# A change to a kernel

A Trainium2 kernel in raw Bass. Each change is traced through the code before it is run; then its result is given, and at the end why.

## The inputs

From the reference program:

~~~python
kernel_name = 'mk_conv_seq_d2_conv_nchw128_4f1c5e'
~~~

The reference program's inputs, by name, type and shape:

~~~text
x: float32 [4, 128, 64, 64]
L0_conv_norm_w: float32 [128]
L0_conv_norm_b: float32 [128]
L0_conv_qkv_w: float32 [384, 128]
L0_conv_qkv_b: float32 [384]
L0_conv_proj_w: float32 [128, 128]
L0_conv_proj_b: float32 [128]
L1_conv_w1: float32 [128, 128, 3, 3]
L1_conv_g1: float32 [128]
L1_conv_b1: float32 [128]
L1_conv_w_off: float32 [18, 128, 3, 3]
L1_conv_b_off: float32 [18]
L1_conv_w2: float32 [128, 128, 3, 3]
L1_conv_g2: float32 [128]
L1_conv_b2: float32 [128]
~~~

## The kernel

This version passes the check below. Parts that the changes do not touch are left out, as marked.

~~~python
import math
import concourse.bass as bass
from concourse import mybir
from contextlib import ExitStack
F32 = mybir.dt.float32
F16 = mybir.dt.float16
I32 = mybir.dt.int32
ALU = mybir.AluOpType
ACT = mybir.ActivationFunctionType
AX = mybir.AxisListType
B, C, HH, WW = 4, 128, 64, 64
N = HH * WW
NG_SIZE = C // 32
EPS = 1e-5
NCH = N // 512
QT = N // 128
# ... lines 17 to 23 stand in the diff
TAPS = 9
NOFF = 2 * TAPS
OPEN = 64
TW = 4
GROUPS = B * N // 128
GPI = N // 128
HALF = 16
NHALF = GROUPS // HALF
WR = TW + 2 + 2 * 2
WC = 12
KW = WR * WC
# ... lines 35 to 38 left out
SLOTS = WW // TW + 2
# ... lines 40 to 46 left out
W_QKV, W_PROJ = 0, 3 * C
W_1 = W_PROJ + C
W_2 = W_1 + TAPS * C
W_OFF = W_2 + TAPS * C
W_MM = W_OFF + TAPS * NOFF
V_NW, V_NB, V_BQ, V_BK, V_BV, V_BP, V_G1, V_B1, V_G2, V_B2 = range(W_MM, W_MM + 10)
W_BOFF = W_MM + 10
W_ALL = W_BOFF + NOFF
# ... lines 55 to 64 left out
def build(nc, x, weights, consts, out):
    x1_dram = nc.dram_tensor("x1_scratch", [B, C, N], F32, kind="Internal").ap()
    xt_dram = nc.dram_tensor("xt_scratch", [ROWS * PITCH, 2 * C], F16, kind="Internal").ap()
    out = out.rearrange("b c h w -> b c (h w)")
    x = x.rearrange("b c h w -> b c (h w)")
    ctx = ExitStack()
    with ctx:
        def sem(name):
            return ctx.enter_context(nc.semaphore(name))
        def sb_in(scope, name, shape, dt):
            return scope.enter_context(nc.sbuf_tensor(name, shape, dt))
        WF = sb_in(ctx, "weights_f32", [128, W_ALL], F32)
        WH = sb_in(ctx, "weights_hi", [128, W_MM], F16)
        WL = sb_in(ctx, "weights_lo", [128, W_MM], F16)
        CN = sb_in(ctx, "constants", [128, K_ALL], F32)
# ... lines 80 to 88 stand in the diff
        HNh = sb_in(l0, "h_hi", [128, N], F16)
        HNl = sb_in(l0, "h_lo", [128, N], F16)
        Qh = sb_in(l0, "q_hi", [128, 2, N], F16)
        Ql = sb_in(l0, "q_lo", [128, 2, N], F16)
        Kh = sb_in(l0, "k_hi", [128, 2, N], F16)
        Kl = sb_in(l0, "k_lo", [128, 2, N], F16)
        Vh = sb_in(l0, "vT_hi", [128, 2, N // 128, VW], F16)
        Vl = sb_in(l0, "vT_lo", [128, 2, N // 128, 128], F16)
        P = sb_in(l0, "probs", [128, CPT, CH], F32)
        PHh = sb_in(l0, "probs_hi", [128, CPT, 512], F16)
        PHl = sb_in(l0, "probs_lo", [128, CPT, 512], F16)
        PDTh = sb_in(l0, "probsT_dma_hi", [128, CPT, 4, 128], F16)
        PDTl = sb_in(l0, "probsT_dma_lo", [128, CPT, 4, 128], F16)
# ... lines 102 to 108 stand in the diff
        NM = sb_in(l0, "neg_max", [128, 2, CPT], F32)
        NB = sb_in(l0, "exp_bias", [128, 2, CPT], F32)
        NMF = sb_in(l0, "neg_max_row", [128, 2, 1], F32)
        AL = sb_in(l0, "chunk_factor", [128, 2, CPT], F32)
        ST6 = sb_in(l0, "gn_stats", [128, NCH, 6], F32)
        l0.close()
        l1 = ExitStack()
        Y = sb_in(l1, "y1_then_z", [128, B, N], F32)
# ... lines 117 to 129 stand in the diff
        HX = sb_in(l1b, "row_hats", [128, 2, HALF, TAPS, WR], F32)
        HY = sb_in(l1b, "col_hats", [128, 2, HALF, TAPS, WC], F32)
        SS = sb_in(l1b, "interp", [128, 2, TAPS, KW], F32)
        STh = sb_in(l1b, "interpT_hi", [128, 2, 8, TAPS, 16], F16)
        STl = sb_in(l1b, "interpT_lo", [128, 2, 8, TAPS, 16], F16)
        SOh = sb_in(l1b, "sampled_hi", [128, 2, TAPS, 128], F16)
        SOl = sb_in(l1b, "sampled_lo", [128, 2, TAPS, 128], F16)
        l1b.close()
        l1c = ExitStack()
        FX = sb_in(l1c, "final", [128, 4 * B, N // 4], F32)
        l1c.close()
        l1.close()
        PS = ctx.enter_context(nc.psum_tensor("psum", [128, 8, 512], F32))
# ... lines 143 to 150 left out
        s_pz = sem("pool_cleared")
        s_x = sem("image_loaded")
        s_tr = [sem(f"probs_dma_transposed{i}") for i in range(CPT)]
        s_xr = [sem(f"residual_loaded{i}") for i in range(2)]
        s_xo = [sem(f"x1_stored{i}") for i in range(2)]
        s_xc = [sem(f"rows_loaded{i}") for i in range(4)]
        s_xs = [sem(f"xt_stored{i}") for i in range(2)]
        s_ld = [sem(f"windows_loaded{i}") for i in range(NBUF)]
        s_fx = [sem(f"final_loaded{i}") for i in range(B)]
        s_fo = sem("final_stored")
        names = dict(
            gn="gn_steps", gs="gn_stats_ready", gp="gn_product", rs="gn_rstd", h32="h_affine", hh="h_hi_ready", hl="h_lo_ready",
            qkv="qkv_product", evh="qkv_hi_ready", evl="qkv_lo_ready",
# ... lines 164 to 170 stand in the diff
            tt="interp_transposed", th="interpT_hi_ready", tl="interpT_lo_ready", mm="sampled",
            xh="sampled_hi_ready", xl="sampled_lo_ready", c2="conv2", z="z_added", dsh="shift_steps",
            l1="bn_steps", l1p="bn_rstd", fl="flag_product", fz="z_cleared", fr="final_sum", fa="final_relu")
        s = {k: sem(v) for k, v in names.items()}
        def after(eng, key, count):
            eng.wait_ge(s[key], count + OPEN)
        def stored(eng, slot_sem, n):
            eng.wait_ge(slot_sem, n * 16 + OPEN)
        def vec(i):
            return WF[:, i:i + 1]
        block = ctx.enter_context(nc.Block())
        @block.sync
        def _(sp):
            sp.dma_start(WF[:, :], weights).then_inc(s_w, 16)
# ... lines 185 to 187 left out
            def x1_store(g):
                b, t = divmod(g, QT)
                sp.wait_ge(s["x1"], g + 1 + OPEN)
                sp.dma_start(x1_dram[b, :, 128 * t:128 * t + 128], XO[:, t % 2, :]).then_inc(s_xo[t % 2], 16)
            for b in range(B):
                for t in range(QT):
                    T_ = b * QT + t
                    for j in range(CPT):
                        U = b * CPI + t * CPT + j
# ... lines 197 to 204 left out
                            sp.dma_start(XIN[:, :], x[nb]).then_inc(s_x, 16)
                        if j == 0:
                            sp.wait_ge(s["x1"], T_ - 1 + OPEN)
                            sp.dma_start(XR[:, t % 2, :], x[b, :, 128 * t:128 * t + 128]).then_inc(s_xr[t % 2], 16)
                        if j == 3 and T_ >= 2:
                            x1_store(T_ - 2)
            for t in (B * QT - 2, B * QT - 1):
# ... lines 212 to 223 stand in the diff
            sp.wait_ge(s_zf, 16 * 28)
            with sp.Fori(0, B) as b:
                for rb in range(NCH):
                    after(sp, "xe", b * NCH + (rb + 1))
                    for y in range(8):
                        slot = (b * IMG_ROWS + (GUARD + 8 * rb + y)) * PITCH + 1
                        dst = bass.AP(xt_dram.tensor, slot * (2 * C), [[2 * C, WW // TW], [SLOTS * 2 * C, TW], [1, 2 * C]])
                        sp.dma_start(dst, XS[64 * (y % 2):64 * (y % 2) + 64, rb % 2, y // 2, :]).then_inc(s_xs[rb % 2], 16)
            for i in range(2):
                stored(sp, s_xs[i], B * NCH * 4)
            after(sp, "l1", L1_FLAG)
# ... lines 235 to 239 left out
            with sp.Fori(0, ny) as iy:
                with sp.Fori(0, nx) as ix:
                    with sp.Fori(0, B) as b:
                        for i in range(HH // TW):
# ... lines 244 to 246 left out
                            for a in range(WC // TW):
                                src = bass.AP(xt_dram.tensor, (slot + a) * (2 * C),
                                              [[PITCH * 2 * C, WR], [SLOTS * 2 * C, TW], [1, WW // TW * 2 * C]])
                                sp.dma_start(XW[WR * TW * a:WR * TW * a + WR * TW, i % NBUF, :, :], src).then_inc(s_ld[i % NBUF], 16)
            for i in range(4 * B):
                if i == 0:
                    after(sp, "z", npass * GROUPS)
                sp.dma_start(FX[:, i, :], x1_dram[i // 4, :, 1024 * (i % 4):1024 * (i % 4) + 1024]).then_inc(s_fx[i // 4], 16)
            for i in range(4 * B):
                after(sp, "fa", i + 1)
                sp.dma_start(out[i // 4, :, 1024 * (i % 4):1024 * (i % 4) + 1024], FX[:, i, :]).then_inc(s_fo, 16)
            sp.wait_ge(s_fo, 4 * B * 16)
        @block.gpsimd
        def _(po):
            for k in s:
                po.sem_inc(s[k], OPEN)
# ... lines 263 to 274 stand in the diff
                if scores:
                    U = b * CPI + t * CPT + j
                    after(po, "ph", U + 1)
                    po.tensor_tensor(PHl[:, j, :], P[:, j, 0:512], PHh[:, j, :], ALU.subtract).then_inc(s["pl"], 1)
            def rstd(b):
                after(po, "gn", b * GN_STEPS + 6)
                po.tensor_tensor(SM[:, 8:9], SM[:, 7:8], SM[:, 0:1], ALU.pow).then_inc(s["rs"], 1)
# ... lines 282 to 295 stand in the diff
                after(po, "hA", (b + 1) * NCH)
                po.memset(Y[:, b, :], 0.0).then_inc(s["fz"], 1)
            after(po, "l1", L1_FLAG)
            npass = po.value_load(CNT[0:1, 0:1], min_val=1, max_val=PASSES)
            def distances(hid, q0, hb, which):
                if which == 0:
                    after(po, "pr", hid * HALF - HALF)
                    po.tensor_tensor(HX[:, hb, :, :, :],
                                     CN[:, K_JR:K_JC].rearrange("p (k j) -> p k j", k=TAPS)[:, None, :, :].to_broadcast([128, HALF, TAPS, WR]),
                                     OFF[:, bass.ds(q0, HALF), 0:TAPS][:, :, :, None].to_broadcast([128, HALF, TAPS, WR]),
                                     ALU.subtract).then_inc(s["hd"], 1)
                else:
                    po.tensor_tensor(HY[:, hb, :, :, :],
                                     CN[:, K_JC:K_LO].rearrange("p (k j) -> p k j", k=TAPS)[:, None, :, :].to_broadcast([128, HALF, TAPS, WC]),
                                     OFF[:, bass.ds(q0, HALF), TAPS:NOFF][:, :, :, None].to_broadcast([128, HALF, TAPS, WC]),
                                     ALU.subtract).then_inc(s["hd"], 1)
            def interp(q, hb, g):
                after(po, "tt", q * 3 - 3)
                for a in range(WC // TW):
                    last = po.tensor_tensor(SS[:, g % 2, :, WR * TW * a:WR * TW * a + WR * TW].rearrange("p k (j x) -> p k j x", j=WR),
                                            HX[:, hb, g, :, :, None].to_broadcast([128, TAPS, WR, TW]),
                                            HY[:, hb, g, :, None, TW * a:TW * a + TW].to_broadcast([128, TAPS, WR, TW]), ALU.mult)
                last.then_inc(s["pr"], 1)
            with po.Fori(0, npass) as n:
# ... lines 320 to 328 left out
                with po.Fori(0, NHALF // 2 - 1) as u:
# ... lines 330 to 333 left out
            after(po, "l1", L1_VAR2)
            po.tensor_tensor(SM[:, 22:23], SM[:, 21:22], SM[:, 0:1], ALU.pow).then_inc(s["l1p"], 1)
        @block.scalar
        def _(act):
            act.wait_ge(s_open, 1)
            act.wait_ge(s_set, 2)
            act.activation(WH[:, :], WF[:, 0:W_MM], ACT.Copy).then_inc(s_wh, 1)
            def unit(b, t, par, j, scores, late2, late4, final, phase):
                U = b * CPI + t * CPT + j
# ... lines 343 to 350 stand in the diff
                    after(act, "T", U - 1)
                    after(act, "av", U - 5)
                    act.activation(PTh[:, (j + 2) % 4, :, :].rearrange("p m q -> p (m q)"), PS[:, 4 + j % 2, :],
                                   ACT.Copy).then_inc(s["hi"], 1)
                if scores:
                    after(act, "nb", U + 1)
# ... lines 357 to 359 left out
                    act.activation(P[:, j, :], sc, ACT.Exp, bias=NB[:, par, j:j + 1]).then_inc(s["exp"], 1)
                    after(act, "exp", U + 1)
                    act.wait_ge(s_tr[j], T_ * 32 + OPEN)
                    act.activation(PHh[:, j, :], P[:, j, 0:512], ACT.Copy).then_inc(s["ph"], 1)
                    if j == 3:
                        after(act, "nm", T_ + 1)
                        after(act, "oc", U - 7)
                        act.activation(AL[:, par, :], NM[:, par, :], ACT.Exp, scale=-1.0, bias=NMF[:, par, :]).then_inc(s["al"], 1)
            def h_hi(b, c):
# ... lines 369 to 371 left out
                act.activation(HNh[:, 512 * c:512 * c + 512], XIN[:, 512 * c:512 * c + 512], ACT.Copy).then_inc(s["hh"], 1)
            for c in range(NCH):
                h_hi(0, c)
            def qkv_hi(b, c, kind, bank):
                after(act, "qkv", b * (3 * NCH) + (3 * c + kind + 1))
                if kind == 2:
                    act.activation(Vh[:, b % 2, 4 * c:4 * c + 4, 0:128], PS[:, bank, :].rearrange("p (m o) -> p m o", m=4),
                                   ACT.Copy).then_inc(s["evh"], 1)
                else:
                    dst = (Qh, Kh)[kind][:, b % 2, 512 * c:512 * c + 512]
                    bias = SM[:, 2:3] if kind == 0 else vec(V_BK)
                    act.activation(dst, PS[:, bank, :], ACT.Identity, bias=bias).then_inc(s["evh"], 1)
            for u in range(3 * NCH):
                qkv_hi(0, u // 3, u % 3, u % 8)
            def extra(b, t, j, phase):
                if phase == T_H and j == 1:
# ... lines 388 to 411 stand in the diff
                after(act, "xt", m + 1)
                act.wait_ge(s_xs[par], (m - par) * 64 + OPEN)
                src = PS[:, 4 + par, :].rearrange("p (t c) -> p t c", c=C)
                act.activation(XS[:, par, :, 0:C], src, ACT.Copy).then_inc(s["xth"], 1)
            def offset_rows(m, par):
                after(act, "of", m + 1)
                after(act, "ot", m - 1)
                for y in range(2):
                    band = slice(256 * y, 256 * y + 256)
                    dst = OE[0:2 * NOFF, par, band].rearrange("p (t r x) -> p t r x", r=TW, x=TW)
                    src = PS[0:2 * NOFF, par, band].rearrange("p (r t x) -> p t r x", r=TW, x=TW)
                    last = act.activation(dst, src, ACT.Copy)
                last.then_inc(s["oe"], 1)
            def offset_pixels(m, par):
                after(act, "ot", m + 1)
                src = PS[:, 2 + par, :].rearrange("p (t k) -> p t k", t=4)[:, :, 0:2 * NOFF]
                act.activation(OR[:, bass.ds(m * 4, 4), :], src, ACT.Copy).then_inc(s["ocp"], 1)
            def offset_image(b, rbs, first):
                for rb in rbs:
                    n = b * NCH + rb
                    if rb < NCH:
# ... lines 433 to 435 left out
                        act.activation(HT[:, rb % 4, :], ys, ACT.Relu, scale=SM[:, 13:14], bias=SM[:, 15:16]).then_inc(s["hA"], 1)
# ... lines 437 to 450 left out
            def interp_hi(q, g, i):
# ... lines 452 to 455 left out
                dst = STh[0:KW, g % 2, :, 3 * i:3 * i + 3, :].rearrange("p t k x -> p k t x")
                act.activation(dst, src, ACT.Copy).then_inc(s["th"], 1)
            def sampled(q, g, i):
# ... lines 459 to 463 left out
                dst = SOh[:, g % 2, :, 16 * t0:16 * (t0 + nt)].rearrange("p k (t x) -> p t k x", x=16)
                act.activation(dst, src, ACT.Copy).then_inc(s["xh"], 1)
            with act.Fori(0, npass) as n:
                def hats(hid, hb, step):
                    shift = SM[:, 32 + step % 2:33 + step % 2]
                    dst = (HX, HY)[step % 2][:, hb, :, :, :]
                    if step < 2:
                        after(act, "hd", hid * 2 + (step + 1))
                        act.activation(dst, dst, ACT.Abs, bias=shift).then_inc(s["hb"], 1)
                    else:
                        after(act, "hb", hid * 2 + (step - 1))
                        act.activation(dst, dst, ACT.Relu, scale=-1.0, bias=1.0).then_inc(s["hx"], 1)
# ... lines 476 to 486 left out
                act.activation(SM[:, 32:34], CN[:, bass.ds((n + first_pass) * 2 + K_SH, 2)], ACT.Copy).then_inc(s["sh"], 1)
# ... lines 488 to 497 left out
            after(act, "l1", L1_AB2)
# ... lines 499 to 502 left out
        def _(ve):
            step = [0]
            def link(ins):
                step[0] += 1
                ins.then_inc(s_set, 1)
                ve.wait_ge(s_set, step[0])
            ve.wait_ge(s_open, 1)
            ve.wait_ge(s_w, 16)
            link(ve.tensor_scalar(WF[:, 0:C], WF[:, 0:C], float(C) ** -0.5, None, ALU.mult))
            ve.wait_ge(s_bp, 2)
            link(ve.tensor_copy(WF[:, 2 * C:3 * C], PS[:, 6, 0:C]))
# ... lines 514 to 520 stand in the diff
            link(ve.tensor_copy(OW1[:, :, NOFF:2 * NOFF], ol))
            link(ve.tensor_copy(OW2[:, :, 0:NOFF], oh))
# ... lines 523 to 529 stand in the diff
                U = b * CPI + t * CPT + j
                T_ = b * QT + t
                if scores:
                    after(ve, "S", U + 1)
                    sc = PS[:, 2 * (j % 2):2 * (j % 2) + 2, :].rearrange("p a n -> p (a n)")
                    ve.tensor_reduce(NM[:, par, j:j + 1], sc, AX.X, ALU.max, negate=True).then_inc(s["mx"], 1)
                    after(ve, "mx", U + 1)
                    ve.tensor_scalar(NB[:, par, j:j + 1], NM[:, par, j:j + 1], PSHIFT, None, ALU.add).then_inc(s["nb"], 1)
                    if j == 3:
                        ve.tensor_reduce(NMF[:, par, :], NM[:, par, :], AX.X, ALU.min).then_inc(s["nm"], 1)
                if phase == T_QKV and j in QKV_STEP:
                    qkv_lo(b + 1, t - T_QKV, QKV_STEP[j], 4 + (j + 1) % 2)
                if late2:
                    after(ve, "hi", U - 1)
                    k = (j + 2) % 4
                    ve.tensor_tensor(PTl[:, k, :, :].rearrange("p m q -> p (m q)"), PS[:, 4 + j % 2, :],
                                     PTh[:, k, :, :].rearrange("p m q -> p (m q)"), ALU.subtract).then_inc(s["lo"], 1)
# ... lines 547 to 550 left out
            def values_add(b, U, T_, par, j):
# ... lines 552 to 554 left out
                if j == 0:
                    after(ve, "al", T_ + 1)
                    after(ve, "on", T_ - 1)
                    ve.tensor_scalar(acc, src, AL[:, par, 0:1], None, ALU.mult).then_inc(s["oc"], 1)
                else:
                    after(ve, "oc", U)
                    ve.scalar_tensor_tensor(acc, src, AL[:, par, j:j + 1], acc, ALU.mult, ALU.add).then_inc(s["oc"], 1)
                if j == 3:
                    after(ve, "oc", U + 1)
                    ve.reciprocal(RC[:, par, :], ACC[:, par, 128:129]).then_inc(s["rc"], 1)
            def x1_out(T_, b, t, par):
                after(ve, "ft", T_ + 1)
                ve.wait_ge(s_xr[par], (T_ - par) * 8 + 16)
                stored_half = (T_ - par) * 8 + OPEN
                ve.wait_ge(s_xo[par], stored_half)
                ve.scalar_tensor_tensor(XO[:, par, :], PS[:, 4, 0:128], SM[:, 3:4], XR[:, par, :],
                                        ALU.add, ALU.add).then_inc(s["x1"], 1)
# ... lines 572 to 577 left out
            def gn_chunk(b, c):
                ve.wait_ge(s_x, b * 16 + 16)
                st = ST6[:, bass.ds(c, 1), :].rearrange("p a n -> p (a n)")
                ve.bn_stats(st, XIN[:, bass.ds(c * 512, 512)]).then_inc(s["gs"], 1)
            def gn_channel(b):
# ... lines 583 to 590 left out
                ve.scalar_tensor_tensor(SM[:, 5:6], SM[:, 4:5], SM[:, 4:5], SM[:, 5:6], ALU.mult, ALU.add).then_inc(s["gn"], 1)
            def gn_group(b, gbank):
# ... lines 593 to 596 left out
                ve.scalar_tensor_tensor(SM[:, 6:7], SM[:, 9:10], SM[:, 9:10], SM[:, 10:11], ALU.mult, ALU.subtract).then_inc(s["gn"], 1)
                after(ve, "gn", g0 + 5)
                ve.tensor_scalar(SM[:, 7:8], SM[:, 6:7], -1.0, EPS, ALU.mult, ALU.add).then_inc(s["gn"], 1)
            def gn_affine(b):
                g0 = b * GN_STEPS
                after(ve, "rs", b + 1)
                ve.tensor_tensor(SM[:, 16:17], SM[:, 8:9], vec(V_NW), ALU.mult).then_inc(s["gn"], 1)
                after(ve, "gn", g0 + 7)
                ve.tensor_tensor(SM[:, 17:18], SM[:, 9:10], SM[:, 16:17], ALU.mult).then_inc(s["gn"], 1)
                after(ve, "gn", g0 + 8)
                ve.tensor_tensor(SM[:, 18:19], vec(V_NB), SM[:, 17:18], ALU.subtract).then_inc(s["gn"], 1)
                after(ve, "gn", g0 + 9)
            def h_affine(b, c):
                xc = XIN[:, 512 * c:512 * c + 512]
                ve.tensor_scalar(xc, xc, SM[:, 16:17], SM[:, 18:19], ALU.mult, ALU.add).then_inc(s["h32"], 1)
            def h_lo(b, c):
                after(ve, "hh", b * NCH + (c + 1))
                sl = slice(512 * c, 512 * c + 512)
                ve.tensor_tensor(HNl[:, sl], XIN[:, sl], HNh[:, sl], ALU.subtract).then_inc(s["hl"], 1)
# ... lines 616 to 625 left out
            def qkv_lo(b, c, kind, bank):
                after(ve, "evh", b * (3 * NCH) + (3 * c + kind + 1))
                if kind == 2:
                    ve.tensor_tensor(Vl[:, b % 2, 4 * c:4 * c + 4, :], PS[:, bank, :].rearrange("p (m o) -> p m o", m=4),
                                     Vh[:, b % 2, 4 * c:4 * c + 4, 0:128], ALU.subtract).then_inc(s["evl"], 1)
                else:
                    hi, lo = ((Qh, Ql), (Kh, Kl))[kind]
                    sl = slice(512 * c, 512 * c + 512)
                    bias = SM[:, 2:3] if kind == 0 else vec(V_BK)
                    ve.scalar_tensor_tensor(lo[:, b % 2, sl], PS[:, bank, :], bias, hi[:, b % 2, sl],
                                            ALU.add, ALU.subtract).then_inc(s["evl"], 1)
            for u in range(3 * NCH):
                qkv_lo(0, u // 3, u % 3, u % 8)
            def extra(b, t, j, phase):
                if phase == T_STATS and j == 0:
                    gn_chunk(b + 1, t - T_STATS)
                if phase == T_GROUP and j == 0:
                    gn_channel(b + 1)
                if phase == T_GROUP and j == 1:
                    gn_group(b + 1, 4)
                if phase == T_GROUP and j == 2:
                    gn_affine(b + 1)
                if phase == T_H and j == 1:
                    h_affine(b + 1, t - T_H)
# ... lines 650 to 673 stand in the diff
                ins.then_inc(s["l1"], 1)
                after(ve, "l1", lstep[0])
            def norm(var_at, v0, gam, bet, sem_n):
                l1(ve.bn_aggr(SM[:, v0:v0 + 2], BS[:, :, :].rearrange("p a b -> p (a b)")))
                l1(ve.tensor_scalar(SM[:, v0 + 1:v0 + 2], SM[:, v0 + 1:v0 + 2], EPS, None, ALU.add))
                assert lstep[0] == var_at
                after(ve, "l1p", sem_n)
                l1(ve.tensor_tensor(SM[:, v0 + 3:v0 + 4], SM[:, v0 + 2:v0 + 3], gam, ALU.mult))
                l1(ve.tensor_tensor(SM[:, v0 + 4:v0 + 5], SM[:, v0:v0 + 1], SM[:, v0 + 3:v0 + 4], ALU.mult))
                l1(ve.tensor_tensor(SM[:, v0 + 5:v0 + 6], bet, SM[:, v0 + 4:v0 + 5], ALU.subtract))
            after(ve, "bs", B * NCH)
            norm(L1_VAR1, 10, vec(V_G1), vec(V_B1), 1)
            assert lstep[0] == L1_AB1
            def offset_finish(b):
                f0 = b * FIN
                od = OFF[:, bass.ds(b * GPI, GPI), :]
                oa = OR[:, bass.ds(b * GPI, GPI), 0:NOFF]
                ob = OR[:, bass.ds(b * GPI, GPI), NOFF:2 * NOFF]
                after(ve, "ocp", b * NCH + NCH)
                ve.tensor_tensor(od, oa, ob, ALU.add).then_inc(s["fin"], 1)
                after(ve, "fin", f0 + 1)
                ve.tensor_tensor(od, od, boff, ALU.add).then_inc(s["fin"], 1)
                after(ve, "fin", f0 + 2)
                ve.tensor_tensor(od, od, low, ALU.max).then_inc(s["fin"], 1)
                after(ve, "fin", f0 + 3)
                ve.tensor_tensor(od, od, HIGH[:, :, :], ALU.min).then_inc(s["fin"], 1)
                after(ve, "fin", f0 + 4)
                ve.tensor_reduce(SM[:, bass.ds(b + 48, 1)], od, AX.XY, ALU.max, apply_absolute_value=True).then_inc(s["fin"], 1)
            def h1_split(b, rbs, first):
                for rb in rbs:
                    n = b * NCH + rb
                    if rb < NCH:
# ... lines 706 to 709 left out
                        ve.tensor_copy(PDh[w], ht).then_inc(s["dsh"], 1)
                        after(ve, "dsh", n + 1)
                        ve.tensor_tensor(PDl[w], ht, PDh[w], ALU.subtract).then_inc(s["hp"], 1)
                    if rb >= 2 or not first:
# ... lines 714 to 716 left out
                        ve.tensor_tensor(xs[:, :, C:2 * C], src, xs[:, :, 0:C], ALU.subtract).then_inc(s["xe"], 1)
# ... lines 718 to 735 left out
            def interp_lo(q, g, i):
# ... lines 737 to 740 left out
                ve.tensor_tensor(lo, src, hi, ALU.subtract).then_inc(s["tl"], 1)
            def sampled_lo(q, g, i):
# ... lines 743 to 747 left out
                ve.tensor_tensor(lo, src, hi, ALU.subtract).then_inc(s["xl"], 1)
            def z_add(q, h, g):
# ... lines 750 to 753 left out
                ve.tensor_tensor(yz, src, yz, ALU.add).then_inc(s["z"], 1)
            with ve.Fori(0, npass) as n:
                def z_stats(h, c):
                    after(ve, "z", n * GROUPS + h * HALF + (4 * c + 4))
                    bs = BS[:, bass.ds(h * 4 + c, 1), :].rearrange("p a n -> p (a n)")
                    ve.bn_stats(bs, yflat[:, bass.ds(h * (HALF * 128) + c * 512, 512)]).then_inc(s["bs"], 1)
# ... lines 760 to 784 left out
            for i in range(4 * B):
                ve.wait_ge(s_fx[i // 4], 64)
                ve.scalar_tensor_tensor(FX[:, i, :], Y[:, i // 4, 1024 * (i % 4):1024 * (i % 4) + 1024], SM[:, 23:24],
                                        FX[:, i, :], ALU.mult, ALU.add).then_inc(s["fr"], 1)
        @block.tensor
        def _(pe):
            def three(dst, lh, ll, rh, rl, start, stop):
                pe.matmul(dst, lh, rh, start=start, stop=False)
                pe.matmul(dst, lh, rl, start=False, stop=False)
                return pe.matmul(dst, ll, rh, start=False, stop=stop)
# ... lines 795 to 797 left out
            pe.matmul(PS[:, 7, 0:1], WF[:, W_PROJ:W_PROJ + C], vec(V_BV), start=True, stop=True).then_inc(s_bp, 1)
            pe.matmul(PS[:, 6, 0:C], WF[:, 2 * C:3 * C], WF[:, W_PROJ:W_PROJ + C], start=True, stop=True).then_inc(s_bp, 1)
            pe.wait_ge(s_ws, 1)
            def scores_of(b, U, t, j):
# ... lines 802 to 804 left out
                for e in range(2):
                    ks = slice(CH * j + 512 * e, CH * j + 512 * e + 512)
                    last = three(PS[:, 2 * (j % 2) + e, :], Qh[:, p, qs], Ql[:, p, qs], Kh[:, p, ks], Kl[:, p, ks], True, True)
                last.then_inc(s["S"], 1)
            def transposes(U, j, bank):
                after(pe, "exp", U + 1)
                after(pe, "lo", U - 1)
                for m in range(4):
                    last = pe.transpose(PS[:, bank, 128 * m:128 * m + 128], P[:, j, 512 + 128 * m:512 + 128 * m + 128], ident)
                last.then_inc(s["T"], 1)
            def values(p, U, T_, j):
                pe.wait_ge(s_tr[j], T_ * 32 + (32 + OPEN))
                after(pe, "oc", U - 1)
                for m in range(8):
# ... lines 819 to 823 left out
                    dst = PS[:, 6 + j % 2, 0:129]
                    pe.matmul(dst, th, Vh[:, p, v, 0:129], start=m == 0, stop=False)
                    pe.matmul(dst[:, 0:128], th, Vl[:, p, v, :], start=False, stop=False)
                    last = pe.matmul(dst, tl, Vh[:, p, v, 0:129], start=False, stop=m == 7)
                last.then_inc(s["av"], 1)
            def unit(b, t, par, j, scores, late2, late4, final, phase):
                U = b * CPI + t * CPT + j
                T_ = b * QT + t
                if scores:
                    if phase == 0 and j == 0:
                        after(pe, "evl", (b + 1) * (3 * NCH))
                    scores_of(b, U, t, j)
                if phase == T_QKV and j in QKV_STEP:
                    after(pe, "lo", U - 2)
                    qkv(b + 1, t - T_QKV, QKV_STEP[j], 4 + (j + 1) % 2)
                if late2:
                    if j == 2:
                        after(pe, "x1", T_ - 1)
                    if phase == T_QKV and (j in (1, 3) or t > T_QKV and j == 0):
                        after(pe, "evl", (b + 1) * (3 * NCH) + 3 * (t - T_QKV) + (j + 1) // 2)
                    if phase == T_REST and j == 0:
                        after(pe, "evl", (b + 2) * (3 * NCH))
                    transposes(U - 2, (j + 2) % 4, 4 + j % 2)
                if late4:
                    values((b + 1) % 2 if phase == 0 else b % 2, U - 4, T_ - 1, j)
                if final and j == 1:
# ... lines 850 to 856 stand in the diff
            def qkv(b, c, kind, bank):
                if kind == 0:
                    after(pe, "hl", b * NCH + (c + 1))
                cs = slice(512 * c, 512 * c + 512)
                if kind < 2:
                    w = slice(kind * C, kind * C + C)
                    last = three(PS[:, bank, :], WH[:, w], WL[:, w], HNh[:, cs], HNl[:, cs], True, True)
                else:
                    w = slice(2 * C, 3 * C)
                    for i in range(4):
                        m = slice(512 * c + 128 * i, 512 * c + 128 * i + 128)
                        last = three(PS[:, bank, 128 * i:128 * i + 128], HNh[:, m], HNl[:, m], WH[:, w], WL[:, w], True, True)
                last.then_inc(s["qkv"], 1)
# ... lines 870 to 873 left out
                    after(pe, "evl", u - 7)
                qkv(0, u // 3, u % 3, u % 8)
            def extra(b, t, j, phase):
                if phase == T_GROUP and j == 1:
                    after(pe, "x1", b * QT + (t - 1))
                    group_means(b + 1, 4)
# ... lines 880 to 895 stand in the diff
            def offset_image(b, rbs, first):
                for rb in rbs:
                    n = b * NCH + rb
                    if rb < NCH:
                        after(pe, "hA", n + 1)
                        after(pe, "xe", n - 1)
                        for t in range(4):
                            tt = slice(128 * t, 128 * t + 128)
                            last = pe.transpose(PS[:, 4 + rb % 2, tt], HT[:, rb % 4, tt], ident)
                        last.then_inc(s["xt"], 1)
                        after(pe, "hp", b * NCH + min(rb + 2, NCH))
                        after(pe, "oe", n - 1)
                        dst = PS[0:2 * NOFF, rb % 2, :].rearrange("p (r w) -> p r w", w=WW)
                        for k in range(TAPS):
                            dx, dy = divmod(k, 3)
                            win = (slice(None), slice(8 * rb + dx, 8 * rb + dx + 8), slice(dy, dy + WW))
                            pe.matmul(dst, OW1[:, k, :], PDh[win], start=k == 0, stop=False)
                            last = pe.matmul(dst, OW2[:, k, :], PDl[win], start=False, stop=k == TAPS - 1)
                        last.then_inc(s["of"], 1)
                    if rb >= 2 or not first:
                        after(pe, "oe", n - 1)
                        after(pe, "ocp", n - 3)
                        for t in range(4):
                            tt = slice(128 * t, 128 * t + 128)
                            last = pe.transpose(PS[:, 2 + rb % 2, tt], OE[:, rb % 2, tt], ident)
                        last.then_inc(s["ot"], 1)
# ... lines 922 to 926 left out
            pe.transpose(PS[0:1, 6, 0:128], SM[:, 28:29], ident).then_inc(s["fl"], 1)
# ... lines 928 to 930 left out
            def interp_transposes(q, g):
                after(pe, "pr", q + 1)
                for i in range(3):
                    after(pe, "tl", q * 3 + (i - 2))
                    for k in range(3):
                        last = pe.transpose(PS[0:KW, i, 128 * k:128 * k + 128], SS[:, g % 2, 3 * i + k, :], ident)
                    last.then_inc(s["tt"], 1)
            def sample(q, g, i):
# ... lines 939 to 942 left out
                for t in range(t0, t0 + nt):
# ... lines 944 to 946 left out
                    last = three(PS[:, 3 + i, 144 * (t - t0):144 * (t - t0) + 144], xw[:, 0:C], xw[:, C:2 * C], sh, sl, True, True)
                last.then_inc(s["mm"], 1)
            def conv2(q, g, dx):
# ... lines 950 to 952 left out
                for k in range(3 * dx, 3 * dx + 3):
                    w = slice(W_2 + k * C, W_2 + k * C + C)
                    last = three(PS[:, 6 + g % 2, 0:128], WH[:, w], WL[:, w], SOh[:, g % 2, k, :], SOl[:, g % 2, k, :], k == 0, k == TAPS - 1)
                if dx == 2:
                    last.then_inc(s["c2"], 1)
# ... lines 958 to 976 left out
def schedule(eng, unit, extra):
    def tile(b, t, par, phase):
        for j in range(CPT):
            first, past = b == 0 and phase == 0, phase is None
# ... lines 981 to 1007 left out
def kernel(**inputs):
# ... lines 1009 to 1024 left out
    dx, dy = np.arange(TAPS) // 3, np.arange(TAPS) % 3
# ... lines 1026 to 1044 left out
~~~

## The check

Each version is built for the chip and then run in the instruction-level simulator with its race detector on. The run must end, and the outputs must be finite and agree with the reference within bounds. A version can fail by a data race, a semaphore race, a deadlock, NaN or inf, wrong values, a read of memory that it has not written, or a refusal by the build. The simulator fills memory that was never written with NaN and refuses most reads of bytes that still belong to an earlier tile. The race detector takes semaphore waits and drains, with what follows from them, as order. Queue order serves between TensorE's matmuls and transposes, except in the row-tile case below; on another engine it does not order a compute instruction's write after an earlier compute instruction's read, whatever the distance. It also counts as data races, when nothing orders them, two engines on one PSUM bank and 32-partition quadrant, reads included; two matmuls from different row tiles of one tiling mode into one bank and quadrant; and two Pool instructions in which different Q7 cores both read or both write the same 16 partitions, the cores being counted from each operand's start partition. A wait on an engine's compute instruction covers its earlier compute instructions. Most reads of SBUF or PSUM bytes last written under another tensor's name are refused, padding included.

## Change 1, to the kernel above

~~~diff
--- before.py
+++ after.py
@@ -17,7 +17,7 @@
 CH = 1024
 CPT = N // CH
 CPI = QT * CPT
-VW = 132
+VW = 130
 T_STATS, T_GROUP, T_H, T_QKV, T_REST = 2, 10, 12, 20, 28
 QKV_STEP = {0: 0, 2: 1, 3: 2}
 PSHIFT = 14.0 * math.log(2.0)
@@ -80,9 +80,9 @@
         OW1 = sb_in(ctx, "offset_w_hi_lo", [128, TAPS, 2 * NOFF], F16)
         OW2 = sb_in(ctx, "offset_w_hi_zero", [128, TAPS, 2 * NOFF], F16)
         SM = sb_in(ctx, "small", [128, 64], F32)
-        ZT = sb_in(ctx, "zeros_f16", [128, 768], F16)
         CNT = sb_in(ctx, "pass_counts", [1, 6], I32)
-        HIGH = sb_in(ctx, "offset_high", [128, GPI, NOFF], F32)
+        WGh = sb_in(ctx, "conv1_w_hi", [128, 3, 3, C], F16)
+        WGl = sb_in(ctx, "conv1_w_lo", [128, 3, 3, C], F16)
         ident = CN[:, K_ID:K_ID + 128]
         l0 = ExitStack()
         XIN = sb_in(l0, "x_image", [128, N], F32)
@@ -102,7 +102,7 @@
         PTh = sb_in(l0, "probsT_hi", [128, CPT, 4, 128], F16)
         PTl = sb_in(l0, "probsT_lo", [128, CPT, 4, 128], F16)
         ACC = sb_in(l0, "values_sum", [128, 2, VW], F32)
-        ON = sb_in(l0, "attn_rows", [128, 2, 128], F32)
+        ON = sb_in(l0, "attn_rows", [128, 128], F32)
         RC = sb_in(l0, "sum_inverse", [128, 2, 1], F32)
         XR = sb_in(l0, "x_residual", [128, 2, 128], F32)
         XO = sb_in(l0, "x1_out", [128, 2, 128], F32)
@@ -117,13 +117,24 @@
         OFF = sb_in(l1, "offsets", [128, B * 32, NOFF], F32)
         BS = sb_in(l1, "bn_stats", [128, B * NCH, 6], F32)
         XS = sb_in(l1, "xt_stage", [128, 2, 4, 2 * C], F16)
+        ZT = sb_in(l1, "zeros_f16", [128, 768], F16)
+        HIGH = sb_in(l1, "offset_high", [128, GPI, NOFF], F32)
         l1a = ExitStack()
-        XC = sb_in(l1a, "x1_rows", [128, 4, 512], F32)
         PDh = sb_in(l1a, "padded_hi", [128, HH + 2, WW + 2], F16)
         PDl = sb_in(l1a, "padded_lo", [128, HH + 2, WW + 2], F16)
-        HT = sb_in(l1a, "h1_rows", [128, 4, 512], F32)
-        OE = sb_in(l1a, "offset_rows", [128, 2, 512], F32)
-        OR = sb_in(l1a, "offset_parts", [128, B * 32, 2 * NOFF], F32)
+        l1d = ExitStack()
+        HT = sb_in(l1d, "h1_rows", [128, 4, 512], F32)
+        OE = sb_in(l1d, "offset_rows", [128, 2, 512], F32)
+        OR = sb_in(l1d, "offset_parts", [128, B * 32, 2 * NOFF], F32)
+        l1d.close()
+        l1e = ExitStack()
+        XC = sb_in(l1e, "x1_rows", [128, 4, 8, WW + 2], F32)
+        VF = sb_in(l1e, "conv1_in", [128, 2, 4, 8, WW // 2], F32)
+        VH = sb_in(l1e, "conv1_in_hi", [128, 4, HH + 2, WW // 2], F16)
+        VL = sb_in(l1e, "conv1_in_lo", [128, 4, HH + 2, WW // 2], F16)
+        S1 = sb_in(l1e, "conv1_copy", [128, 2, 256], F32)
+        EO = sb_in(l1e, "conv1_pair", [128, 2, 2, 256], F32)
+        l1e.close()
         l1a.close()
         l1b = ExitStack()
         XW = sb_in(l1b, "xt_windows", [128, NBUF, WW // TW, 2 * C], F16)
@@ -164,7 +175,8 @@
             S="scores", mx="chunk_max", nb="exp_bias_ready", exp="chunk_exp", nm="row_max", al="factor_ready", ph="probs_hi_ready", pl="probs_lo_ready",
             T="probs_transposed", hi="probsT_hi_ready", lo="probsT_lo_ready",
             av="values", oc="values_added", rc="sum_inverse_ready", on="attn_rows_ready", ft="attn_transposed", x1="x1_ready",
-            chi="rows_hi_ready", clo="rows_lo_ready", cv="conv1", ye="y1_ready", bs="y1_stats",
+            wg="conv1_w_steps", vf="conv1_in_ready", chi="conv1_in_hi_ready", clo="conv1_in_lo_ready", cv="conv1", m1="conv1_copied",
+            eo="conv1_pair_ready", ye="y1_ready", bs="y1_stats",
             hA="h1_ready", hp="h1_split", of="offset_conv", oe="offset_rows_ready", ot="offset_transposed",
             ocp="offset_copied", xt="h1_transposed", xth="h1T_hi_ready", xe="h1T_ready",
             hd="distances", hb="distances_abs", hx="hats_ready", pr="interp_ready", fin="offset_steps", sh="pass_shift",
@@ -212,12 +224,13 @@
                 x1_store(t)
             for par in range(2):
                 sp.wait_ge(s_xo[par], B * QT // 2 * 16 + OPEN)
-            sp.wait_ge(s_pz, 1)
+            sp.wait_ge(s_pz, 5)
             zeros = xt_dram.rearrange("(p a b) c -> p a (b c)", p=128, b=3)
             with sp.Fori(0, B) as b:
                 for rb in range(NCH):
-                    after(sp, "clo", b * NCH + (rb - 3))
-                    sp.dma_start(XC[:, rb % 4, :], x1_dram[b, :, 512 * rb:512 * rb + 512]).then_inc(s_xc[rb % 4], 16)
+                    after(sp, "vf", b * NCH + (rb - 3))
+                    rows = x1_dram[b, :, 512 * rb:512 * rb + 512].rearrange("c (r w) -> c r w", w=WW)
+                    sp.dma_start(XC[:, rb % 4, :, 1:WW + 1], rows).then_inc(s_xc[rb % 4], 16)
                     if rb < 7:
                         zs = bass.ds(b * (ZREP // 4) + rb * (ZREP // 28), ZREP // 28)
                         sp.dma_start(zeros[:, zs, :], ZT[:, None, :].to_broadcast([128, ZREP // 28, 768])).then_inc(s_zf, 16)
@@ -263,12 +276,11 @@
             for k in s_xo + s_xs + s_tr:
                 po.sem_inc(k, OPEN)
             po.sem_inc(s_open, 1)
-            po.memset(ZT[:, :], 0.0).then_inc(s_pz, 1)
             po.memset(OW2[:, :, :], 0.0).then_inc(s_pz, 1)
             po.memset(SM[:, 0:1], -0.5).then_inc(s_pz, 1)
             po.memset(SM[:, 1:2], 1.0).then_inc(s_pz, 1)
             po.memset(Vh[:, :, :, 128:129], 1.0).then_inc(s_pz, 1)
-            po.wait_ge(s_pz, 5)
+            po.wait_ge(s_pz, 4)
             after(po, "gn", 6)
             po.tensor_tensor(SM[:, 8:9], SM[:, 7:8], SM[:, 0:1], ALU.pow).then_inc(s["rs"], 1)
             def unit(b, t, par, j, scores, late2, late4, final, phase):
@@ -282,14 +294,58 @@
             def extra(b, t, j, phase):
                 if phase == T_GROUP and j == 1:
                     rstd(b + 1)
+                if b == 0 and phase == T_H:
+                    conv1_weights((t - T_H) * CPT + j)
+            def conv1_weights(k):
+                g = WF[:, W_1:W_2].rearrange("p (d y c) -> p d y c", d=3, y=3)
+                new = WF[:, W_2:W_2 + TAPS * C].rearrange("p (n d c) -> p n d c", n=3, d=3)
+                half = WF[:, 0:3 * C].rearrange("p (d c) -> p d c", d=3)
+                after(po, "wg", k)
+                if k == 0:
+                    op = po.tensor_scalar(new[:, 0], g[:, :, 2], -1.0, None, ALU.mult)
+                elif k == 1:
+                    op = po.tensor_tensor(half, g[:, :, 0], g[:, :, 2], ALU.add)
+                elif k == 2:
+                    op = po.tensor_scalar(half, half, 0.5, None, ALU.mult)
+                elif k == 3:
+                    op = po.tensor_scalar(g[:, :, 1], g[:, :, 1], 0.5, None, ALU.mult)
+                elif k == 4:
+                    op = po.tensor_tensor(new[:, 1], half, g[:, :, 1], ALU.add)
+                elif k == 5:
+                    op = po.tensor_tensor(new[:, 2], half, g[:, :, 1], ALU.subtract)
+                elif k < 9:
+                    op = po.tensor_scalar(WGh[:, k - 6], new[:, k - 6], 1.0, None, ALU.mult)
+                elif k < 12:
+                    op = po.tensor_tensor(WGl[:, k - 9], new[:, k - 9], WGh[:, k - 9], ALU.subtract)
+                if k < 12:
+                    op.then_inc(s["wg"], 1)
             schedule(po, unit, extra)
             after(po, "x1", B * QT)
             po.memset(OE[:, :, :], 0.0)
+            po.memset(ZT[:, :], 0.0).then_inc(s_pz, 1)
+            for t in (VH, VL):
+                po.memset(t[:, :, 0, :], 0.0)
+                po.memset(t[:, :, HH + 1, :], 0.0).then_inc(s_pz, 1)
+            po.memset(XC[:, :, :, 0:1], 0.0)
+            po.memset(XC[:, :, :, WW + 1:WW + 2], 0.0).then_inc(s_pz, 1)
             for t in (PDh, PDl):
                 po.memset(t[:, 0, :], 0.0)
                 po.memset(t[:, HH + 1, :], 0.0)
                 po.memset(t[:, 1:HH + 1, 0:1], 0.0)
                 po.memset(t[:, 1:HH + 1, WW + 1:WW + 2], 0.0).then_inc(s_pz, 1)
+            po.wait_ge(s_pz, 10)
+            def conv1_in(b, rb):
+                n = b * NCH + rb
+                po.wait_ge(s_xc[rb % 4], (b * 2 + (rb // 4 + 1)) * 16)
+                after(po, "clo", n - 1)
+                xc = XC[:, rb % 4, :, :]
+                ends = [xc[:, :, k:k + WW].rearrange("p r (i e) -> p e r i", e=2) for k in (0, 1, 2)]
+                po.tensor_tensor(VF[:, rb % 2, 0:2, :, :], ends[0], ends[2], ALU.subtract)
+                po.tensor_tensor(VF[:, rb % 2, 2, :, :], ends[1][:, 0], ends[1][:, 1], ALU.add)
+                po.tensor_tensor(VF[:, rb % 2, 3, :, :], ends[1][:, 1], ends[1][:, 0], ALU.subtract).then_inc(s["vf"], 1)
+            with po.Fori(0, B) as b:
+                for rb in range(NCH):
+                    conv1_in(b, rb)
             after(po, "l1", L1_VAR1)
             po.tensor_tensor(SM[:, 12:13], SM[:, 11:12], SM[:, 0:1], ALU.pow).then_inc(s["l1p"], 1)
             for b in range(B):
@@ -343,8 +399,8 @@
                 T_ = b * QT + t
                 if final and j == 0:
                     after(act, "rc", T_ - 1)
-                    after(act, "ft", T_ - 3)
-                    act.activation(ON[:, par, :], ACC[:, par, 0:128], ACT.Copy, scale=RC[:, par, :]).then_inc(s["on"], 1)
+                    after(act, "ft", T_ - 2)
+                    act.activation(ON[:, :], ACC[:, par, 0:128], ACT.Copy, scale=RC[:, par, :]).then_inc(s["on"], 1)
                 if phase == T_QKV and j in QKV_STEP:
                     qkv_hi(b + 1, t - T_QKV, QKV_STEP[j], 4 + (j + 1) % 2)
                 if late2:
@@ -388,24 +444,26 @@
                     h_hi(b + 1, t - T_H)
             schedule(act, unit, extra)
             after(act, "x1", B * QT)
-            act.wait_ge(s_pz, 7)
-            def conv1_out(m, bank):
+            act.wait_ge(s_pz, 10)
+            def conv1_hi(b, rb):
+                n = b * NCH + rb
+                after(act, "vf", n + 1)
+                after(act, "cv", b * NCH + (min(rb + 2, NCH) - NCH))
+                act.activation(VH[:, :, 1 + 8 * rb:9 + 8 * rb, :], VF[:, rb % 2, :, :, :], ACT.Copy).then_inc(s["chi"], 1)
+            def conv1_copy(m, rb):
                 after(act, "cv", m + 1)
-                act.activation(Y[:, :, :].rearrange("p b n -> p (b n)")[:, bass.ds(m * 512, 512)], PS[:, bank, :],
-                               ACT.Copy).then_inc(s["ye"], 1)
+                after(act, "eo", 2 * m - 2)
+                act.activation(S1[:, rb % 2, :], PS[:, 2 * (rb % 4) + 1, 0:256], ACT.Copy).then_inc(s["m1"], 1)
             def conv1_image(b, first):
                 for rb in range(NCH):
-                    act.wait_ge(s_xc[rb % 4], (b * 2 + (rb // 4 + 1)) * 16)
-                    after(act, "cv", b * NCH + (min(rb + 2, NCH) - NCH))
-                    act.activation(PDh[:, 1 + 8 * rb:9 + 8 * rb, 1:WW + 1],
-                                   XC[:, rb % 4, :].rearrange("p (r w) -> p r w", w=WW), ACT.Copy).then_inc(s["chi"], 1)
+                    conv1_hi(b, rb)
                     if rb >= 2 or not first:
-                        conv1_out(b * NCH + (rb - 2), (rb - 2) % 4)
+                        conv1_copy(b * NCH + (rb - 2), (rb - 2) % NCH)
             conv1_image(0, True)
             with act.Fori(1, B) as b:
                 conv1_image(b, False)
             for m in (B * NCH - 2, B * NCH - 1):
-                conv1_out(m, m % 4)
+                conv1_copy(m, m % NCH)
             after(act, "l1", L1_AB1)
             after(act, "ye", B * NCH)
             def h1_staged(m, par):
@@ -514,7 +572,7 @@
             link(ve.tensor_scalar(SM[:, 2:3], vec(V_BQ), float(C) ** -0.5, None, ALU.mult))
             ve.wait_ge(s_wh, 1)
             link(ve.tensor_tensor(WL[:, :], WF[:, 0:W_MM], WH[:, :], ALU.subtract))
-            ve.wait_ge(s_pz, 4)
+            ve.wait_ge(s_pz, 3)
             oh = WH[:, W_OFF:W_MM].rearrange("p (k o) -> p k o", k=TAPS)
             ol = WL[:, W_OFF:W_MM].rearrange("p (k o) -> p k o", k=TAPS)
             link(ve.tensor_copy(OW1[:, :, 0:NOFF], oh))
@@ -523,7 +581,6 @@
             ve.wait_ge(s_k, 16)
             boff = WF[:, W_BOFF:W_BOFF + NOFF][:, None, :].to_broadcast([128, GPI, NOFF])
             low = CN[:, K_LO:K_SH].rearrange("p (q k) -> p q k", q=GPI)
-            link(ve.tensor_scalar(HIGH[:, :, :], low, float(HH + 1), None, ALU.add))
             ve.tensor_tensor(SM[:, 3:4], PS[:, 7, 0:1], vec(V_BP), ALU.add).then_inc(s_ws, 1)
             ve.wait_ge(s_ws, 1)
             def unit(b, t, par, j, scores, late2, late4, final, phase):
@@ -650,24 +707,45 @@
                 if phase == T_H and j == 2:
                     h_lo(b + 1, t - T_H)
             schedule(ve, unit, extra)
-            ve.wait_ge(s_pz, 7)
-            def conv1_stats(m, bank):
+            ve.wait_ge(s_pz, 10)
+            link(ve.tensor_scalar(HIGH[:, :, :], low, float(HH + 1), None, ALU.add))
+            def conv1_lo(b, rb):
+                after(ve, "chi", b * NCH + (rb + 1))
+                rows = slice(1 + 8 * rb, 9 + 8 * rb)
+                ve.tensor_tensor(VL[:, :, rows, :], VF[:, rb % 2, :, :, :], VH[:, :, rows, :], ALU.subtract).then_inc(s["clo"], 1)
+            def conv1_pair(m, rb):
+                after(ve, "m1", m + 1)
+                m2 = PS[:, 2 * (rb % 4) + 1, 256:512]
+                ve.tensor_tensor(EO[:, rb % 2, 0, :], m2, S1[:, rb % 2, :], ALU.add).then_inc(s["eo"], 1)
+                ve.tensor_tensor(EO[:, rb % 2, 1, :], S1[:, rb % 2, :], m2, ALU.subtract).then_inc(s["eo"], 1)
+            def conv1_y(m, rb):
+                after(ve, "eo", 2 * m + 2)
+                y = Y[:, :, :].rearrange("p b n -> p (b n)")[:, bass.ds(m * 512, 512)].rearrange("p (r i e) -> p e r i", i=WW // 2, e=2)
+                m03 = PS[:, 2 * (rb % 4), :].rearrange("p (e r i) -> p e r i", e=2, i=WW // 2)
+                eo = EO[:, rb % 2, :, :].rearrange("p e (r i) -> p e r i", i=WW // 2)
+                ve.tensor_tensor(y, m03, eo, ALU.add).then_inc(s["ye"], 1)
+            def conv1_stats(m):
                 after(ve, "ye", m + 1)
                 bs = BS[:, bass.ds(m, 1), :].rearrange("p a n -> p (a n)")
-                ve.bn_stats(bs, PS[:, bank, :]).then_inc(s["bs"], 1)
+                ve.bn_stats(bs, Y[:, :, :].rearrange("p b n -> p (b n)")[:, bass.ds(m * 512, 512)]).then_inc(s["bs"], 1)
             def conv1_image(b, first):
                 for rb in range(NCH):
-                    after(ve, "chi", b * NCH + (rb + 1))
-                    w = (slice(None), slice(1 + 8 * rb, 9 + 8 * rb), slice(1, WW + 1))
-                    ve.tensor_tensor(PDl[w], XC[:, rb % 4, :].rearrange("p (r w) -> p r w", w=WW), PDh[w],
-                                     ALU.subtract).then_inc(s["clo"], 1)
+                    n = b * NCH + rb
                     if rb >= 2 or not first:
-                        conv1_stats(b * NCH + (rb - 2), (rb - 2) % 4)
+                        conv1_pair(n - 2, (rb - 2) % NCH)
+                    conv1_lo(b, rb)
+                    if rb >= 2 or not first:
+                        conv1_y(n - 2, (rb - 2) % NCH)
+                    if rb >= 3 or not first:
+                        conv1_stats(n - 3)
             conv1_image(0, True)
             with ve.Fori(1, B) as b:
                 conv1_image(b, False)
             for m in (B * NCH - 2, B * NCH - 1):
-                conv1_stats(m, m % 4)
+                conv1_pair(m, m % NCH)
+                conv1_stats(m - 1)
+                conv1_y(m, m % NCH)
+            conv1_stats(B * NCH - 1)
             lstep = [0]
             def l1(ins):
                 lstep[0] += 1
@@ -850,7 +928,7 @@
                     after(pe, "on", T_ - 1)
                     if late4:
                         after(pe, "lo", U - 2)
-                    pe.transpose(PS[:, 4, 0:128], ON[:, par, :], ident).then_inc(s["ft"], 1)
+                    pe.transpose(PS[:, 4, 0:128], ON[:, :], ident).then_inc(s["ft"], 1)
             def group_means(b, bank):
                 after(pe, "gn", b * GN_STEPS + 3)
                 pe.matmul(PS[:, bank, 0:2], CN[:, K_GRP:K_GRP + 128], SM[:, 4:6], start=True, stop=True).then_inc(s["gp"], 1)
@@ -880,16 +958,19 @@
                     after(pe, "gn", (b + 1) * GN_STEPS + 4)
             schedule(pe, unit, extra)
             after(pe, "x1", B * QT)
+            after(pe, "wg", 12)
             with pe.Fori(0, B) as b:
                 for rb in range(NCH):
                     after(pe, "clo", b * NCH + min(rb + 2, NCH))
                     after(pe, "ye", b * NCH + (rb - 3))
-                    after(pe, "bs", b * NCH + (rb - 3))
-                    for k in range(TAPS):
-                        dx, dy = divmod(k, 3)
-                        w = slice(W_1 + k * C, W_1 + k * C + C)
-                        win = (slice(None), slice(8 * rb + dx, 8 * rb + dx + 8), slice(dy, dy + WW))
-                        last = three(PS[:, rb % 4, :].rearrange("p (r w) -> p r w", w=WW), WH[:, w], WL[:, w], PDh[win], PDl[win], k == 0, k == TAPS - 1)
+                    for v in (2, 3, 0, 1):
+                        dst = PS[:, 2 * (rb % 4) + v // 2, 256 * (v % 2):256 * (v % 2) + 256]
+                        for dx in range(3):
+                            w = slice(W_1 + 3 * dx * C, W_1 + 3 * dx * C + C)
+                            wh, wl = (WGh[:, v - 1, dx, :], WGl[:, v - 1, dx, :]) if v else (WH[:, w], WL[:, w])
+                            rows = slice(8 * rb + dx, 8 * rb + dx + 8)
+                            vh, vl = (t[:, v, rows, :].rearrange("p r i -> p (r i)") for t in (VH, VL))
+                            last = three(dst, wh, wl, vh, vl, dx == 0, dx == 2)
                     last.then_inc(s["cv"], 1)
             after(pe, "ye", B * NCH)
             after(pe, "bs", B * NCH)
~~~

### Trace

1. Diff in order.
- VW 132→130: shapes of Vh and ACC.
- ZT and HIGH leave ctx; WGh and WGl [128,3,3,128] F16 enter it.
- ON loses its second slot.
- l1 gains ZT and HIGH. l1a keeps PDh and PDl. A new l1d holds HT, OE, OR and is closed. A new l1e holds XC (8×66 rows), VF, VH, VL, S1, EO.
- Semaphores wg, vf, m1, eo are added.
- Sync waits `s_pz` 5 and loads XC columns 1..64, paced by vf.
- Pool: one early memset fewer; conv1_weights; late memsets of ZT, VH, VL, XC edges; wait 10; conv1_in.
- Scalar: ft T_-2; conv1_hi and conv1_copy.
- Vector: pz 3, then 10; HIGH is made late; conv1_lo, pair, y, stats.
- Tensor: ON read; wg 12; four products into banks 2*(rb%4) and the next.

2. VW. The matmuls use `Vh[:, p, v, 0:129]`, ACC uses column 128, and the memset covers 128:129. A row of 130 holds all of these. Closed.

3. ON with one slot. The scalar unit of tile T_ writes the rows of tile T_-2, so rows of T_-3 must have been transposed: a count of T_-2. The new `after(act, "ft", T_ - 2)` asks for exactly that. At T_=2 it needs 0, at T_=3 it needs 1, which comes from the unit of tile 2 at j==1. There is no cycle, and PE still waits `"on", T_ - 1`.

4. s_pz counts. Early: OW2, SM0, SM1, Vh = 4, matching `po.wait_ge(s_pz, 4)`. Vector's 3 covers OW2 and both SM columns. Late: ZT 5, VH 6, VL 7, XC 8, PDh 9, PDl 10. Scalar, Vector and Pool wait for 10. Sync waits for 5, before the XC edge memsets. Does its DMA collide with them? It writes columns 1..64, while the memsets write columns 0 and 65. The bytes are disjoint.

5. New layout over l0, in bytes from the scope's start. Y 65536, OFF 9216 →74752, BS 768 →75520, XS 4096 →79616, ZT 1536 →81152, HIGH 2304 →83456, PDh and PDl 8712 each →about 100880. From there l1e, all ends approximate: XC 8448 →109328, VF 8192 →117520, VH 16896 →134416, VL →151312, S1 →153360, EO →157456. In l0, XO starts at about 174872, so the output stores still reading XO do not meet the late memsets. Everything else underneath is finished when `after(po, "x1", B * QT)` passes.

6. conv1_weights. For each dx: v=0 uses WH at tap dy=0 (g0); new[0] = -g2; half = (g0+g2)/2; g1 is halved; new[1] = half+g1/2; new[2] = half-g1/2. Each step waits wg k, so every read follows its writer's completion. WF's old W_1 and W_2 values have already been copied into WH and WL. 4 tiles × 4 units give k = 0..15, and 12 do work. PE's wait of wg 12 is met.

7. Arithmetic. VF0 = x[2i]-x[2i+2], VF1 = x[2i+1]-x[2i+3], VF2 = the sum of the middle two, VF3 = second middle minus first. Bank+1 holds v=2 at 0:256 and v=3 at 256:512. EO0 = v2+v3 and EO1 = v2-v3. y even = v0+EO0; y odd = v1+EO1, where v1 carries -g2. This is the two-output, three-tap scheme, and it is right.

8. Rotation. Is EO overwritten while conv1_y still reads it? At n=5 pair(3) writes slot 1, last read by y(1). In trip n=4, stats(1) waited ye 2, so y(1) is complete. At the tail, pair(30) follows stats(28), which waited ye 29, and pair(31) follows stats(29), which waited ye 30. S1 is guarded by `"eo", 2 * m - 2`: m=2 waits 2, the pair of m=0. VF is guarded by `"clo", n - 1`: n=2 waits 1. XC is guarded by vf: rb=4 waits 1. VH row reuse at b=1, rb=0 waits cv 2; at rb=7 it waits 8.

9. PSUM. Block n writes banks 2*(n%4) and +1 after ye n-3, so block n-4 has been consumed. Scalar reads the odd bank before m1, and Vector reads it after m1, so those two do not share a bank at once. The four products of a bank run one after another, each starting with its own `dx == 0`. By the PSUM page of the Trainium skill a later `first_mm` clears bits and not data, so the finished 256 columns stay. Each Vector instruction has one PSUM input. Pool touches none.

10. l1d against l1e. `l1d.close()` precedes the l1e allocations, so both start at about 100880. HT →about 109072, OE about 109072..113168, OR →about 131600. VF occupies about 109328..117520. Who writes OE, and when? `po.memset(OE[:, :, :], 0.0)` runs right after x1 B*QT, before conv1. Then the XC loads write the first 256 bytes of OE's range, and conv1_in writes VF on all 128 partitions over the rest of it.

11. Is OE refreshed before its reader? In the offset phase, Scalar writes `OE[0:2 * NOFF, par, band]`, which is partitions 0..35 only. PE then runs `pe.transpose(PS[:, 2 + rb % 2, tt], OE[:, rb % 2, tt], ident)` over all 128 partitions. Partitions 36..127 were zeros from the memset under the old layout; now they were last written under the name VF (conv1_in), or XC for the first 256 bytes. Pool's printed code after conv1_in has rstd powers, `memset(Y...)` and the offset work; no OE memset follows.

12. Would it matter numerically? Columns 36..127 of the transposed output are dropped by `[:, :, 0:2 * NOFF]`, and the VF values are finite, so the values might survive. The check, however, refuses most reads of bytes last written under another tensor's name. The first such read is at b=0, rb=0's transpose (OE slot 0), issued in the trip for rb=2.

13. Ordering around that read: Scalar enters the phase after ye B*NCH, and PE waits the same plus bs, so conv1's accesses to VF are complete before OE is rewritten. No race comes earlier there. HT rows are written in full before they are read, and OR is written by offset_pixels before offset_finish.

14. Weighing. The conv1 rewrite, its counts and its banks close. The one suspect found is the same on every schedule: OE's padding partitions are zeroed before conv1 buffers overlay them, and PE later reads them as OE. The forecast is a refused stale read at the first offset transpose.

Verdict before the run: it reads memory that it has not written, or goes out of bounds (chance of passing: 5 in 100).

### Result

The version deadlocked.

~~~text
DeadlockException: Deadlock detected!
simulate(): machine quiescent with 6 timeline(s) still parked — deadlock:
  The program has branches, so an instruction said to be still to come may never run.
  Core 0: PL is stuck at I-4843 (EventSemaphore, just before kernel.py:290): conv1_w_steps (Sem160) is 76 and must be >= 77. Everything found on this core that adds to it has run; PL I-4836 (TensorTensor, kernel.py:319) is the last in program order.
  Core 0: DVE is stuck at I-13971 (EventSemaphore, just before kernel.py:618): values (Sem154) is 126 and must be >= 127. PE I-21105 (Matmult, kernel.py:905) would add 1, but comes 24 instructions after I-21080, where PE is stuck; 265 more instructions would add to it.
  Core 0: PE is stuck at I-21080 (EventSemaphore, just before kernel.py:903): probs_dma_transposed2 (Sem112) is 560 and must be >= 576. SP I-430 (DmaTransposeAnt, kernel.py:213) would add 16, but SP is stuck at it; 224 more instructions would add to it.
  Core 0: ACT is stuck at I-7077 (Activation, kernel.py:416): probs_lo_ready (Sem150) is 126 and must be >= 127. PL I-4844 (TensorTensor, kernel.py:290) would add 1, but comes 1 instruction after I-4843, where PL is stuck; 265 more instructions would add to it.
  Core 0: SP is stuck at I-430 (DmaTransposeAnt, kernel.py:213): probs_lo_ready (Sem150) is 126 and must be >= 127. PL I-4844 (TensorTensor, kernel.py:290) would add 1, but comes 1 instruction after I-4843, where PL is stuck; 265 more instructions would add to it.
~~~

## Trying a fix

`conv1_w_steps` is `wg`. With `OPEN` = 64, 76 means 12 increments and the 77 awaited is `k` = 13. In `conv1_weights` only `k < 12` increments, yet `after(po, "wg", k)` is emitted for every `k`, and the phase from `T_H` to `T_QKV` is eight tiles of four units, not the four of step 6. `k` = 12 passes; 13 never can. Pool therefore withholds `pl` for U = 62 (126, awaiting 127), and SP, ACT, PE and DVE stall behind it. The change's unguarded wait set this off; it belongs only to calls that do work. Steps 10 to 12 separately found the `OE` padding overwritten by `XC` and `VF`. Its memset must move, if the padding is to be zeros at the transposes, behind the last `clo` and before Pool's `l1p` increment, which Scalar's `L1_AB1` wait covers.

~~~diff
--- before.py
+++ after.py
@@ -301,5 +301,6 @@
                 new = WF[:, W_2:W_2 + TAPS * C].rearrange("p (n d c) -> p n d c", n=3, d=3)
                 half = WF[:, 0:3 * C].rearrange("p (d c) -> p d c", d=3)
-                after(po, "wg", k)
+                if k < 12:
+                    after(po, "wg", k)
                 if k == 0:
                     op = po.tensor_scalar(new[:, 0], g[:, :, 2], -1.0, None, ALU.mult)
@@ -322,5 +323,4 @@
             schedule(po, unit, extra)
             after(po, "x1", B * QT)
-            po.memset(OE[:, :, :], 0.0)
             po.memset(ZT[:, :], 0.0).then_inc(s_pz, 1)
             for t in (VH, VL):
@@ -347,4 +347,6 @@
                 for rb in range(NCH):
                     conv1_in(b, rb)
+            after(po, "clo", B * NCH)
+            po.memset(OE[:, :, :], 0.0)
             after(po, "l1", L1_VAR1)
             po.tensor_tensor(SM[:, 12:13], SM[:, 11:12], SM[:, 0:1], ALU.pow).then_inc(s["l1p"], 1)
~~~

Twelve waits now match twelve increments, and PE's `wg` 12 is still supplied. Vector reaches `clo` `B * NCH` without needing anything later from Pool, so the new wait closes no cycle. It follows every read of `VF` and `XC`, and the memset precedes the `l1p` increment that leads to Scalar's `OE` writes. The remaining risk is conv1 code that has not run before, in its races or values; its counts and arithmetic close when traced. Chance of passing: 82 in 100.

The patched version passed the check.

The pass confirms the `wg` guard and the moved `OE` memset together; neither of the two was run alone, nor the patched version on a chip. It cures the deadlock and gives up no part of the change. The Pool wait on `clo` precedes one on `L1_VAR1`, which already follows it. "Its memset must move" is too strong: a place for `OE` outside `l1e`'s bytes would also do. The eight-tile span guesses at `schedule`'s left-out lines.

## Why change 1 failed

A wait for a count is satisfiable only if the code issues that many increments: a wait that stands outside the guard on the increments must not ask for more than those increments give. Here the wait of k = 12 may stay outside, and that of k = 13 may not. Before the change Pool had no `wg` chain, so its idle units waited for nothing of that kind.

The second rule is the check's: most reads of bytes last written under another tensor's name are refused, padding included. In the earlier layout `OE` shared no bytes with `XC` or conv1's other buffers, so its early memset held.

The code's arithmetic decides the deadlock. A chip would hang too: the Trainium skill's page on debugging hangs lists unsatisfiable semaphore waits as a cause. This was not run on a chip.

The trace in hindsight. Step 6 went wrong. It wrote "k = 0..15, and 12 do work" and "Each step waits wg k", yet never compared k = 13 with a final count of 12, though its own range included it. It assumed that idle calls do nothing, but the wait stands above the `if`. The range was likely short as well: `h_affine(b + 1, t - T_H)` covers `NCH` = 8 chunks, which would take k to 31; the lines of `schedule` are left out. Step 14's statement that the counts close is false for the same reason.

Step 10 has a small slip: the XC loads write 252 of the first 256 bytes of OE's range, and the last four are column 65, which the XC edge memset writes; all 256 still bear XC's name. Step 9 has another: "The four products of a bank" should be two, since `v // 2` puts v = 0 and 1 in the even bank and v = 2 and 3 in the odd one. Its conclusion about the finished 256 columns is not affected.

The stale OE padding of steps 10 to 12 is supported by the printed layout, but the deadlock came first, so whether the check refuses that read was never seen in a run. The patched version does not have it: its OE memset stands behind `after(po, "clo", B * NCH)`, after the last reads of VF and XC and before the `l1p` power on which Scalar's offset work depends.

To carry over. When numbered steps are hung on a schedule with more slots than steps, run the first two idle slots by hand and compare each wait that stands outside the guard with the final value of its semaphore.
